# A change to a kernel

A Trainium2 kernel in Tile for eight cores. Each change is traced through the code before it is run; then its result is given, and at the end why.

## The inputs

From the reference program:

~~~python
kernel_name = 'mk_seq_postln_d1_jaxref_r8_2254fb'
~~~

The reference program's inputs, by name, type and shape, before any split over the cores:

~~~text
L0_attn_x: bfloat16 [2, 1024, 128]
L0_attn_in_w: bfloat16 [128, 512]
L0_attn_conv_w: bfloat16 [256, 1, 4]
L0_attn_conv_b: bfloat16 [256]
L0_attn_x_proj_w: bfloat16 [256, 96]
L0_attn_dt_w: bfloat16 [64, 256]
L0_attn_dt_b: bfloat16 [256]
L0_attn_A_log: bfloat16 [256, 16]
L0_attn_D: bfloat16 [256]
L0_attn_out_w: bfloat16 [256, 128]
L0_attn_norm_w: bfloat16 [128]
L0_ffn_centroids: bfloat16 [8, 128]
L0_ffn_ln_g: bfloat16 [8, 128]
L0_ffn_ln_b: bfloat16 [8, 128]
L0_ffn_w1: bfloat16 [8, 128, 512]
L0_ffn_b1: bfloat16 [8, 512]
L0_ffn_w2: bfloat16 [8, 512, 128]
L0_ffn_b2: bfloat16 [8, 128]
~~~

## The kernel

This version passes the check below.

~~~python
import math
import concourse.bass as bass
from concourse import mybir
AF = mybir.ActivationFunctionType
ALU = mybir.AluOpType
GROUP = [list(range(8))]
EPS = 1e-5
NEG = -1e30
def input_shard_spec():
    return {
        "L0_attn_x": ("core_a", None, None),
        "L0_attn_dt_w": (None, "core_b"),
        "L0_attn_dt_b": ("core_b",),
        "L0_attn_A_log": ("core_b", "hbm"),
        "L0_attn_D": ("core_b",),
    }
def kernel(tc, ins, outs):
    nc = tc.nc
    ctx = []
    def enter(cm):
        v = cm.__enter__()
        ctx.append(cm)
        return v
    try:
        body(tc, nc, ins, outs, enter)
    finally:
        for cm in reversed(ctx):
            cm.__exit__(None, None, None)
def body(tc, nc, ins, outs, enter):
    bf, fh, f32 = mybir.dt.bfloat16, mybir.dt.float16, mybir.dt.float32
    I = lambda n: ins["L0_attn_" + n]
    F = lambda n: ins["L0_ffn_" + n]
    out = outs[0]
    V, G, S, T = nc.vector, nc.gpsimd, nc.scalar, nc.tensor
    cst = enter(tc.sbuf_pool(name="cst", bufs=1))
    wk = enter(tc.sbuf_pool(name="wk", bufs=2))
    pA = enter(tc.psum_pool(name="pA", bufs=4))
    pB = enter(tc.psum_pool(name="pB", bufs=2))
    pY = enter(tc.psum_pool(name="pY", bufs=1))
    pO = enter(tc.psum_pool(name="pO", bufs=1))
    dr = enter(tc.tile_pool(name="dr", bufs=1, space=bass.MemoryType.DRAM))
    def C(name, shape, dt=f32):
        return cst.tile(shape, dt, name=name)
    def PA(shape=(128, 512), dt=f32):
        return pA.tile(list(shape), dt, name="a", tag="a")
    xq = C("xq", [128, 8, 128], bf)
    yr = [C(f"yr{c}", [128, 8, 64], bf) for c in range(2)]
    ev = [C(f"ev{c}", [128, 8, 128], bf) for c in range(2)]
    cc = enter(tc.collective(replica_groups=GROUP, shared_outs=[xq[:], yr[0][:], yr[1][:], ev[0][:], ev[1][:]], sems=5))
    enter(tc.manual_schedule())
    def a2a(dst, src, sem):
        i = cc.remote_dma_broadcast_einops(dst[:], src, remote_sem=cc.sems[sem], rearrange="R p S f -> S p R f")
        cc.wait_inc(cc.sems[sem], i, acquire=[dst[:]])
    xr = [C(f"xr{c}", [128, 4, 128], bf) for c in range(2)]
    xsrc = I("x")[0].rearrange("(c p a) d -> c p a d", c=2, a=4)
    win = C("win", [128, 512], bf)
    cvb = C("cvb", [128, 256, 4], bf)
    nw = C("nw", [128, 1], bf)
    cb = C("cb", [128, 2], bf)
    xpw = C("xpw", [128, 2, 96], bf)
    dtw = C("dtw", [64, 128], bf)
    dtb = C("dtb", [1, 128], bf)
    alog = C("alog", [128, 8], bf)
    xs = C("xs", [128, 8, 128], bf)
    outw = C("outw", [128, 2, 128], bf)
    w1 = C("w1", [128, 8, 512], bf)
    w2 = C("w2", [128, 8, 4, 128], bf)
    glc = C("glc", [24, 128], bf)
    b1x = C("b1x", [33, 512], bf)
    b2 = C("b2", [8, 128], bf)
    Dv = C("Dv", [128, 1], bf)
    ld = nc.sync.dma_start
    ld(out=xr[0][:], in_=xsrc[0])
    ld(out=win[:], in_=I("in_w")[:, :])
    ld(out=cvb[:].rearrange("p d k -> p (d k)"), in_=I("conv_w")[:, :, :].rearrange("d o k -> o (d k)").to_broadcast([128, 1024]))
    S.dma_start(out=nw[:], in_=I("norm_w")[:].unsqueeze(1))
    ld(out=xpw[:], in_=I("x_proj_w")[:, :].rearrange("(k p) j -> p k j", k=2))
    ld(out=dtw[:], in_=I("dt_w")[:, :])
    ld(out=xr[1][:], in_=xsrc[1])
    ld(out=cb[:], in_=I("conv_b")[:].rearrange("(k p) -> p k", k=2))
    ld(out=dtb[:], in_=I("dt_b")[:].unsqueeze(0))
    ld(out=alog[:], in_=I("A_log")[:, :])
    ld(out=glc[16:24, :], in_=F("centroids")[:, :])
    ld(out=w1[:], in_=F("w1")[:, :, :].rearrange("e d f -> d e f"))
    ld(out=outw[:], in_=I("out_w")[:, :].rearrange("(h p) d -> p h d", h=2))
    ld(out=Dv[:], in_=I("D")[:].unsqueeze(1))
    ld(out=xs[:].rearrange("p s d -> p (s d)"), in_=I("x")[0].rearrange("(p s) d -> p (s d)", s=8))
    ld(out=b2[:], in_=F("b2")[:, :])
    S.preload_act_table_set("silu_and_others")
    zz = C("zz", [128, 512], bf)
    V.memset(zz[:], 0.0)
    id32 = C("id32", [128, 128], f32)
    G.memset(id32[:], 0.0)
    G.affine_select(out=id32[:], in_=id32[:], compare_op=ALU.not_equal, fill=1.0, base=0,
                    pattern=[[-1, 128]], channel_multiplier=1)
    ones = C("ones", [1, 512], fh)
    pw = C("pw", [128, 4], f32)
    hT = C("hT", [128, 1027], fh)
    kc = C("kc", [128, 4], f32)
    V.memset(pw[:], -0.5)
    V.memset(hT[:, 0:3], 0.0)
    V.memset(kc[:, 0:1], EPS * EPS)
    V.memset(kc[:, 1:2], EPS)
    V.memset(kc[:, 2:3], math.log(2.0))
    V.memset(kc[:, 3:4], 1.0)
    idb = C("idb", [128, 128], bf)
    idh = C("idh", [128, 128], fh)
    rhx = C("rhx", [128, 144], bf)
    V.tensor_copy(idh[:], id32[:])
    V.tensor_copy(idb[:], id32[:])
    pob = pO.tile([128, 512], f32, name="po")
    def fill(n, a=144):
        for i in range(n):
            T.matmul(pob[:, a:512], lhsT=zz[:, 0:128], rhs=zz[:, a:512], start=True, stop=True)
    def filla(n):
        w = PA()
        for i in range(n):
            T.matmul(w[:], lhsT=zz[:, 0:128], rhs=zz[:], start=True, stop=True)
    V.memset(b1x[:], 0.0)
    fill(4, 0)
    dve_pid = V.partition_id()
    dhV, nhV = (dve_pid // 2) % 2, dve_pid % 2
    sp_pid = nc.sync.partition_id()
    nhS = sp_pid % 2
    wc = C("wc", [128, 4, 256], fh)
    cb32 = C("cb32", [128, 2])
    nw32 = C("nw32", [128, 1])
    wres = C("wres", [128, 128], fh)
    Dd = C("Dd", [128, 128], fh)
    An = C("An", [128, 8])
    u = C("u", [128, 2, 1024], fh)
    uf = u[:].rearrange("p k t -> p (k t)")
    sres = C("sres", [128, 2, 512], f32)
    BT = C("BT", [128, 8, 8], fh)
    duT = C("duT", [128, 8, 128], fh)
    dlt = C("dlt", [128, 1024], f32)
    st = [C(f"st{n}", [128, 1024], bf) for n in range(8)]
    Cbc = [C(f"Cbc{c}", [128, 8, 512], fh) for c in range(2)]
    fr = [dict() for _ in range(2)]
    def stats(c):
        ssq = wk.tile([128, 4], f32, name="ssq")
        junk = wk.tile([128, 2, 128], f32, name="junk")
        junk2 = wk.tile([128, 2, 128], f32, name="junk2")
        for a in range(2):
            S.activation(junk[:, a, :], xr[c][:, a, :], AF.Square, accum_out=ssq[:, a:a + 1])
        for a in range(2, 4):
            V.scalar_tensor_tensor(out=junk2[:, a - 2, :], in0=xr[c][:, a, :], scalar=1.0, in1=xr[c][:, a, :],
                                   op0=ALU.mult, op1=ALU.mult, accum_out=ssq[:, a:a + 1])
        fr[c]["ssq"] = ssq
    def rfac(c):
        ssq = fr[c]["ssq"]
        ms = wk.tile([128, 4], f32, name="ms")
        G.tensor_scalar(out=ms[:], in0=ssq[:], scalar1=1.0 / 128, scalar2=EPS, op0=ALU.mult, op1=ALU.add)
        rr = wk.tile([128, 4], fh, name="rr")
        G.tensor_tensor(out=rr[:], in0=ms[:], in1=pw[:], op=ALU.pow)
        fr[c]["rr"] = rr
    def trans(c):
        tp = PA((128, 4, 128), bf)
        for a in range(4):
            T.transpose(tp[:, a, :], xr[c][:, a, :], idb[:])
        xt = wk.tile([128, 4, 128], fh, name="xt")
        S.copy(xt[:], tp[:])
        fr[c]["xt"] = xt
    def rbc(c):
        rb = PA((128, 4, 128))
        for a in range(4):
            T.matmul(rb[:, a, :], lhsT=fr[c]["rr"][:, a:a + 1].to_broadcast([128, 128]), rhs=idh[:], start=True, stop=True)
        fr[c]["rb"] = rb
    def hmul(c):
        V.tensor_tensor(out=hT[:, 3 + c * 512:3 + (c + 1) * 512].rearrange("d (p a) -> d a p", a=4),
                        in0=fr[c]["xt"][:], in1=fr[c]["rb"][:], op=ALU.mult)
    def conv_mm(c, m, ks):
        if ks[0] == 0:
            fr[c]["up", m] = PA()
        up = fr[c]["up", m]
        for k in ks:
            T.matmul(up[:], lhsT=wc[:, k, m * 128:(m + 1) * 128], rhs=hT[:, c * 512 + k:c * 512 + k + 512],
                     start=(k == 0), stop=(k == 3))
    def conv_act(c, m):
        S.activation(u[:, m, c * 512:(c + 1) * 512], fr[c]["up", m][:], AF.Silu, bias=cb32[:, m:m + 1])
    def conv(c, m):
        conv_mm(c, m, range(4))
        conv_act(c, m)
    def res_mm(c):
        rp = PA()
        T.matmul(rp[:], lhsT=wres[:], rhs=hT[:, 3 + c * 512:3 + (c + 1) * 512], start=True, stop=True)
        fr[c]["rp"] = rp
    def res_act(c):
        S.activation(sres[:, c, :], fr[c]["rp"][:], AF.Silu)
    pj = [dict() for _ in range(2)]
    wdt = C("wdt", [128, 2, 128], fh)
    def prep_dt():
        xpt = PA((64, 2, 128), bf)
        for k in range(2):
            T.transpose(xpt[:, k, :], xpw[:, k, 0:64], idb[:])
        xT = C("xpT", [64, 2, 128], bf)
        S.copy(xT[:], xpt[:])
        fr[0]["xpT"] = xT
    def prep_wdt():
        xT = fr[0]["xpT"]
        wp = PA((128, 2, 128))
        for k in range(2):
            T.matmul(wp[:, k, :], lhsT=xT[:, k, :], rhs=dtw[:], start=True, stop=True)
        fr[0]["wp"] = wp
    def wdt_copy():
        V.tensor_copy(wdt[:], fr[0]["wp"][:])
    def load_w2():
        ld(out=w2[:].rearrange("p e k d -> p e (k d)"), in_=F("w2")[:, :, :].rearrange("e (p k) d -> p e (k d)", k=4))
    def proj_b(c):
        pb = PA((128, 4, 16))
        for t in range(4):
            for k in range(2):
                T.matmul(pb[:, t, :], lhsT=u[:, k, c * 512 + t * 128:c * 512 + (t + 1) * 128], rhs=xpw[:, k, 64:80],
                         start=(k == 0), stop=(k == 1))
        pj[c]["pb"] = pb
    def bcopy(c):
        V.tensor_copy(BT[:, 4 * c:4 * c + 4, :], pj[c]["pb"][:, :, bass.ds(nhV * 8, 8)])
    def proj_c(c):
        pc = PA((16, 512))
        for k in range(2):
            T.matmul(pc[:], lhsT=xpw[:, k, 80:96], rhs=u[:, k, c * 512:(c + 1) * 512], start=(k == 0), stop=(k == 1))
        pj[c]["pc"] = pc
    def ccopy(c, eng):
        cs = wk.tile([16, 512], fh, name="cs")
        (V.tensor_copy if eng is V else S.copy)(cs[:], pj[c]["pc"][:])
        scr = dr.tile([16, 512], fh, name=f"scr{c}")
        nc.sync.dma_start(out=scr[:], in_=cs[:])
        for hf in range(2):
            nc.sync.dma_start(out=Cbc[c][:, 4 * hf:4 * hf + 4, :],
                              in_=scr[bass.ds(nhS * 8 + 4 * hf, 4), :].unsqueeze(0).to_broadcast([128, 4, 512]))
    def proj_x(c):
        px = PA()
        T.matmul(px[:], lhsT=dtb[:], rhs=ones[:], start=True, stop=False)
        for k in range(2):
            T.matmul(px[:], lhsT=wdt[:, k, :], rhs=u[:, k, c * 512:(c + 1) * 512], start=False, stop=(k == 1))
        pj[c]["px"] = px
        for nm, dt in (("ab", f32), ("ex", f32), ("ln", f32), ("du", fh)):
            pj[c][nm] = wk.tile([128, 512], dt, name=nm)
    ALL = slice(0, 512)
    HALF = [slice(0, 256), slice(256, 512)]
    def pabs(c, eng, h=ALL):
        px, ab = pj[c]["px"], pj[c]["ab"]
        if eng is V:
            V.tensor_scalar(out=ab[:, h].bitcast(mybir.dt.uint32), in0=px[:, h].bitcast(mybir.dt.uint32), scalar1=0x7FFFFFFF, scalar2=None, op0=ALU.bitwise_and)
        else:
            S.activation(ab[:, h], px[:, h], AF.Abs)
    def sp_ex(c, h=ALL):
        S.activation(pj[c]["ex"][:, h], pj[c]["ab"][:, h], AF.Exp, scale=-1.0)
    def sp_ln(c, h=ALL):
        S.activation(pj[c]["ln"][:, h], pj[c]["ex"][:, h], AF.Ln, bias=1.0)
    def delta(c, h=ALL):
        V.scalar_tensor_tensor(out=dlt[:, c * 512 + h.start:c * 512 + h.stop], in0=pj[c]["px"][:, h], scalar=0.0,
                               in1=pj[c]["ln"][:, h], op0=ALU.max, op1=ALU.add)
    def dmul(c, h=ALL):
        sl = slice(c * 512 + h.start, c * 512 + h.stop)
        V.tensor_tensor(out=pj[c]["du"][:, h], in0=dlt[:, sl], in1=uo[:, sl], op=ALU.mult)
    def dutr(c, ts=range(4)):
        du = pj[c]["du"]
        if ts[0] == 0:
            pj[c]["pt"] = PA((128, 4, 128), fh)
        pt = pj[c]["pt"]
        for t in ts:
            T.transpose(pt[:, t, :], du[:, t * 128:(t + 1) * 128], idh[:])
    def ducopy(c, t0=0, t1=4):
        V.tensor_copy(duT[:, 4 * c + t0:4 * c + t1, :], pj[c]["pt"][:, t0:t1, :])
    uo = C("uo", [128, 1024], fh)
    def uown(c):
        V.tensor_copy(uo[:, c * 512:(c + 1) * 512], uf[:, bass.ds(dhV * 1024 + c * 512, 512)])
    dgs = {}
    def diag(c, n):
        d = wk.tile([128, 4, 128], fh, name="dg", bufs=8)
        G.affine_select(out=d[:], in_=BT[:, 4 * c:4 * c + 4, n].unsqueeze(2).to_broadcast([128, 4, 128]),
                        compare_op=ALU.is_equal, fill=0.0, base=0, pattern=[[0, 4], [-1, 128]], channel_multiplier=1)
        dgs[c, n] = d
    dAs, bds = {}, {}
    def expA(c, n):
        d = wk.tile([128, 512], f32, name="dA", bufs=9)
        S.activation(d[:], dlt[:, c * 512:(c + 1) * 512], AF.Exp, scale=An[:, n:n + 1])
        dAs[c, n] = d
    def bdm(c, n, ts=range(4)):
        if ts[0] == 0:
            bds[c, n] = pB.tile([128, 512], f32, name="bd")
        bd = bds[c, n]
        for t in ts:
            T.matmul(bd[:, t * 128:(t + 1) * 128], lhsT=duT[:, 4 * c + t, :], rhs=dgs[c, n][:, t, :], start=True, stop=True)
    def scan(c, n):
        V.tensor_tensor_scan(out=st[n][:, c * 512:(c + 1) * 512], data0=dAs[c, n][:], data1=bds[c, n][:],
                             initial=(0.0 if c == 0 else st[n][:, 511:512]), op0=ALU.mult, op1=ALU.add)
    ys = [None, None]
    def cmul(c, n, eng):
        sc = wk.tile([128, 512], bf, name="sc", bufs=6)
        eng.tensor_tensor(out=sc[:], in0=st[n][:, c * 512:(c + 1) * 512], in1=Cbc[c][:, n, :], op=ALU.mult)
        scs[c, n] = sc
    def ymm(c, n):
        if n == 0:
            ys[c] = pY.tile([128, 512], f32, name="y")
        T.matmul(ys[c][:], lhsT=idb[:], rhs=scs.pop((c, n))[:], start=(n == 0), stop=(n == 7))
    scs = {}
    def ymd(c):
        T.matmul(ys[c][:], lhsT=Dd[:], rhs=uo[:, c * 512:(c + 1) * 512], start=False, stop=False)
    def gate(c):
        yg = wk.tile([128, 8, 64], bf, name="yg")
        V.tensor_tensor(out=yg[:], in0=ys[c][:].rearrange("d (j s) -> d s j", s=8),
                        in1=sres[:, c, :].rearrange("d (j s) -> d s j", s=8), op=ALU.mult)
        a2a(yr[c], yg[:], 1 + c)
    MB = C("MB", [128, 2, 512], bf)
    glT = C("glT", [128, 24])
    iot = C("iot", [128, 8], mybir.dt.uint32)
    LM = C("LM", [128, 8, 128], bf)
    CE = C("CE", [33, 8, 32], bf)
    ohs = [C(f"oh{c}", [128, 4, 32], bf) for c in range(2)]
    owx = C("owx", [128, 2, 144], bf)
    xqT = C("xqT", [128, 2, 128], bf)
    avg = C("avg", [128, 128], f32)
    def consts_late():
        G.iota(iot[:], pattern=[[1, 8]], base=0, channel_multiplier=0)
        G.memset(CE[0:32], 1.0)
        G.affine_select(out=CE[0:32], in_=CE[0:32], compare_op=ALU.is_equal, fill=0.0, base=0,
                        pattern=[[-1, 8], [1, 32]], channel_multiplier=0)
        G.affine_select(out=CE[0:32], in_=CE[0:32], compare_op=ALU.is_equal, fill=0.0, base=0,
                        pattern=[[0, 8], [-1, 32]], channel_multiplier=1)
        G.memset(CE[32:33], NEG)
        G.affine_select(out=CE[32:33], in_=CE[32:33], compare_op=ALU.not_equal, fill=0.0, base=0,
                        pattern=[[-1, 8], [1, 32]], channel_multiplier=0)
        for o in ohs:
            G.memset(o[:], 0.0)
        G.memset(avg[:], 1.0 / 128)
    def loads_pool():
        G.dma_start(out=glc[0:8, :], in_=F("ln_g")[:, :])
        G.dma_start(out=glc[8:16, :], in_=F("ln_b")[:, :])
        G.dma_start(out=b1x[0:8, :], in_=F("b1")[:, :])
    def prep_gl():
        gp = PA((128, 24), bf)
        T.transpose(gp[:], glc[:], idb[0:24, 0:24])
        V.tensor_copy(glT[:], gp[:])
    def lmask():
        lf = LM[:].rearrange("p e c -> p (e c)")
        for g in range(2):
            V.tensor_copy(lf[:, 516 * g:516 * g + 484:161], glT[:, 8 + 4 * g:12 + 4 * g])
    def mb_mm(g, js):
        if js[0] < 0:
            pj[0]["mb", g] = PA()
        mp = pj[0]["mb", g]
        for j in js:
            if j < 0:
                T.matmul(mp[:], lhsT=CE[:, 4 * g:4 * g + 4, :], rhs=b1x[:], start=True, stop=False)
            else:
                T.matmul(mp[:], lhsT=LM[:, 4 * g + j, :], rhs=w1[:, 4 * g + j, :], start=False, stop=(j == 3))
    def mb_act(g, eng):
        (V.tensor_copy if eng is V else S.copy)(MB[:, g, :], pj[0]["mb", g][:])
    pa = {}
    def prep_aff1():
        mp = PA((128, 8))
        T.matmul(mp[:], lhsT=avg[:], rhs=glT[:, 16:24], start=True, stop=True)
        ot = PA((128, 2, 128), bf)
        for h in range(2):
            T.transpose(ot[:, h, :], outw[:, h, :], idb[:])
        pa["mp"], pa["ot"] = mp, ot
    def prep_affv():
        c2 = C("c2", [128, 8])
        V.tensor_tensor(out=c2[:], in0=glT[:, 16:24], in1=pa["mp"][:], op=ALU.subtract)
        pa["c2"] = c2
    def prep_affo():
        oT = C("oT", [128, 2, 128])
        S.copy(oT[:], pa["ot"][:])
        pa["oT"] = oT
    def prep_aff2a():
        oc = PA((128, 2, 8))
        for h in range(2):
            T.matmul(oc[:, h, :], lhsT=pa["oT"][:, h, :], rhs=pa["c2"][:], start=True, stop=True)
        pa["ocp"] = oc
    def prep_aff2():
        oc = pa["ocp"]
        ocs = C("ocs", [128, 2, 8])
        S.copy(ocs[:], oc[:])
        pa["oc"] = ocs
    def prep_aff3():
        c2, oc = pa["c2"], pa["oc"]
        c22 = C("c22", [128, 8])
        G.tensor_copy(owx[:, :, 128:136], oc[:])
        G.tensor_scalar(out=c22[:], in0=c2[:], scalar1=2.0, scalar2=1.0, op0=ALU.mult, op1=ALU.mult)
        G.tensor_copy(rhx[:, 128:136], c22[:])
        G.tensor_tensor(out=rhx[:, 136:144], in0=c22[:], in1=rhx[:, 128:136], op=ALU.subtract)
        G.tensor_tensor(out=owx[:, :, 136:144], in0=oc[:], in1=owx[:, :, 128:136], op=ALU.subtract)
    def prep_aff0():
        G.tensor_scalar(out=Dd[:], in0=id32[:], scalar1=Dv[:, 0:1], scalar2=0.5, op0=ALU.mult, op1=ALU.mult)
        G.tensor_scalar(out=rhx[:, 0:128], in0=id32[:], scalar1=2.0, scalar2=1.0, op0=ALU.mult, op1=ALU.mult)
        G.tensor_copy(owx[:, :, 0:128], outw[:])
    w1g = C("w1g", [128, 8, 512], bf)
    def prep_w1g(e):
        S.mul(w1g[:, e, :], w1[:, e, :], glT[:, e:e + 1])
    def prep_x():
        xp = PA((128, 2, 128), bf)
        for b in range(2):
            T.transpose(xp[:, b, :], xq[:, 4 * b, :], idb[:])
        pa["xp"] = xp
    def prep_xa():
        S.copy(xqT[:], pa["xp"][:])
    def tail(c):
        po = pob[:, 0:144]
        for q in range(5):
            for b in range(2):
                ob = po[64 * b:64 * b + 64, :]
                if q == 0:
                    T.matmul(ob, lhsT=xqT[:, b, 64 * c:64 * c + 64], rhs=rhx[:], start=True, stop=False)
                else:
                    T.matmul(ob, lhsT=yr[c][:, 4 * b + q - 1, :], rhs=owx[:, (q - 1) // 2, :], start=False, stop=(q == 4))
        yield 0
        bs = wk.tile([128, 6], f32, name="bs")
        V.bn_stats(out=bs[:], in_=po[:, 0:128])
        af = wk.tile([128, 8], f32, name="af")
        V.tensor_reduce(out=af[:], in_=po[:, 128:144].rearrange("p (t e) -> p e t", t=2), axis=mybir.AxisListType.X, op=ALU.add)
        mv = wk.tile([128, 2], f32, name="mv")
        V.bn_aggr(out=mv[:], in_=bs[:])
        rs = wk.tile([128, 4], f32, name="rs")
        S.activation(rs[:, 0:1], mv[:, 1:2], AF.Ln, scale=1.0 + EPS, bias=kc[:, 0:1])
        S.activation(rs[:, 1:2], rs[:, 0:1], AF.Exp, scale=-0.5)
        mx = wk.tile([128, 8], f32, name="mx")
        V.max(out=mx[:], in_=af[:])
        ix = wk.tile([128, 8], mybir.dt.uint32, name="ix")
        V.max_index(out=ix[:], in_max=mx[:], in_values=af[:])
        oh = ohs[c]
        xn = wk.tile([128, 128], bf, name="xn")
        def onehot():
            V.tensor_tensor(out=oh[:, :, 0:8], in0=iot[:].unsqueeze(1).to_broadcast([128, 4, 8]),
                            in1=ix[:, 0:1].unsqueeze(1).to_broadcast([128, 4, 8]), op=ALU.is_equal)
        if c == 0:
            onehot()
            yield 1
            nb = wk.tile([128, 1], f32, name="nb")
            V.scalar_tensor_tensor(out=nb[:], in0=mv[:, 0:1], scalar=-1.0, in1=rs[:, 1:2], op0=ALU.mult, op1=ALU.mult)
            S.activation(xn[:], po[:, 0:128], AF.Identity, scale=rs[:, 1:2], bias=nb[:])
        else:
            yield 1
            V.tensor_scalar(out=xn[:], in0=po[:, 0:128], scalar1=mv[:, 0:1], scalar2=rs[:, 1:2], op0=ALU.subtract, op1=ALU.mult)
            onehot()
        yield 2
        tp = PA((128, 128), bf)
        T.transpose(tp[:], xn[:], idb[:])
        xnT = wk.tile([128, 128], bf, name="xnT")
        S.copy(xnT[:], tp[:])
        to = PA((128, 128), bf)
        T.transpose(to[:], oh[:].rearrange("p a b -> p (a b)"), idb[:])
        ohT = wk.tile([128, 128], bf, name="ohT")
        if c == 0:
            S.copy(ohT[:], to[:])
        else:
            V.tensor_copy(ohT[:], to[:])
        S.activation(rs[:, 2:3], mv[:, 1:2], AF.Ln, bias=kc[:, 1:2])
        S.activation(rs[:, 3:4], rs[:, 2:3], AF.Exp, scale=-0.5, bias=kc[:, 2:3])
        yield 3
        hs = {}
        def zmask(es, zs):
            for k in range(4):
                for e, zp in zip(es, zs):
                    j = e % 4
                    T.matmul(zp[:, k, :], lhsT=MB[32 * j:32 * j + 32, e // 4, k::4], rhs=ohT[32 * j:32 * j + 32, :],
                             start=(k == 0), stop=False)
        def zmain(es, zs, dve):
            for e, zp in zip(es, zs):
                for k in range(4):
                    T.matmul(zp[:, k, :], lhsT=w1g[:, e, k::4], rhs=xnT[:], start=False, stop=(k == 3))
                h = wk.tile([128, 4, 128], bf, name="h", bufs=9)
                if e in dve:
                    V.tensor_scalar(out=h[:], in0=zp[:], scalar1=0.0, scalar2=None, op0=ALU.max)
                else:
                    S.activation(h[:], zp[:], AF.Relu)
                hs[e] = h
        fps = {}
        def first():
            fps[0] = pY.tile([128, 512], f32, name="y")[:, 0:128]
            T.matmul(fps[0], lhsT=ohT[0:8, :], rhs=b2[:], start=True, stop=False)
        def second(e):
            for k in range(4):
                T.matmul(fps[0], lhsT=hs[e][:, k, :], rhs=w2[:, e, k, :], start=False, stop=(e == 7 and k == 3))
        al = wk.tile([128, 4], f32, name="al")
        x2 = wk.tile([128, 128], f32, name="x2")
        alp = wk.tile([128, 2], f32, name="alp")
        def alpha1():
            V.tensor_scalar(out=al[:, 0:1], in0=mx[:, 0:1], scalar1=rs[:, 3:4], scalar2=-160.0, op0=ALU.mult, op1=ALU.max)
            V.tensor_scalar(out=x2[:], in0=po[:, 0:128], scalar1=mv[:, 0:1], scalar2=rs[:, 3:4], op0=ALU.subtract, op1=ALU.mult)
        def alpha2():
            S.activation(al[:, 1:2], al[:, 0:1], AF.Exp, scale=-0.5)
            V.tensor_scalar(out=alp[:, 0:1], in0=al[:, 1:2], scalar1=1.0, scalar2=None, op0=ALU.add)
            V.reciprocal(alp[:, 1:2], alp[:, 0:1])
        z1 = [PA((128, 4, 128)) for _ in range(4)]
        if c == 0:
            zmask(range(0, 4), z1)
            yield 35
            zmain(range(0, 4), z1, ())
            yield 4
            alpha1()
            alpha2()
            yield 5
            z2 = [PA((128, 4, 128)) for _ in range(4)]
            zmask(range(4, 8), z2)
            zmain(range(4, 8), z2, ())
            yield 6
            first()
            for e in range(8):
                second(e)
        else:
            alpha1()
            zmask(range(0, 4), z1)
            zmain(range(0, 4), z1, (1, 3))
            alpha2()
            yield 4
            first()
            z2 = [pB.tile([128, 4, 128], f32, name="bd") for _ in range(2)]
            z2 += [pob[:, :].rearrange("p (k t) -> p k t", k=4), PA((128, 4, 128))]
            zmask((4, 5, 6, 7), z2)
            zmain((4, 5, 6, 7), z2, (5, 7))
            for e in range(8):
                second(e)
        yield 7
        o = wk.tile([128, 128], f32, name="o")
        V.scalar_tensor_tensor(out=o[:], in0=fps[0], scalar=alp[:, 1:2], in1=x2[:], op0=ALU.mult, op1=ALU.add)
        bs2 = wk.tile([128, 6], f32, name="bs2")
        V.bn_stats(out=bs2[:], in_=o[:])
        mv2 = wk.tile([128, 2], f32, name="mv2")
        V.bn_aggr(out=mv2[:], in_=bs2[:])
        yield 8
        r2 = wk.tile([128, 2], f32, name="r2")
        S.activation(r2[:, 0:1], mv2[:, 1:2], AF.Ln, bias=kc[:, 1:2])
        S.activation(r2[:, 1:2], r2[:, 0:1], AF.Exp, scale=-0.5)
        on = wk.tile([128, 128], bf, name="on")
        V.tensor_scalar(out=on[:], in0=o[:], scalar1=mv2[:, 0:1], scalar2=r2[:, 1:2], op0=ALU.subtract, op1=ALU.mult)
        i = cc.remote_dma_broadcast_einops(ev[c][:], on[:], remote_sem=cc.sems[3 + c], repeat="R p f -> S p R f")
        cc.wait_inc(cc.sems[3 + c], i, acquire=[ev[c][:]])
        dst = out[:, c * 512:(c + 1) * 512, :].rearrange("b (j s) d -> b j (s d)", s=8)
        nc.sync.dma_start(out=dst, in_=ev[c][:].rearrange("p r d -> p (r d)"))
        yield 9
    stats(0)
    loads_pool()
    trans(0)
    fill(4, 0)
    rfac(0)
    V.memset(ones[:], 1.0)
    V.memset(b1x[32:33, :], 1.0)
    V.tensor_copy(nw32[:], nw[:])
    wcm = lambda m: V.scalar_tensor_tensor(
        out=wc[:, :, 128 * m:128 * m + 128], in0=cvb[:, 128 * m:128 * m + 128, :].rearrange("p d k -> p k d"), scalar=nw32[:, 0:1],
        in1=win[:, 128 * m:128 * m + 128].unsqueeze(1).to_broadcast([128, 4, 128]), op0=ALU.mult, op1=ALU.mult)
    wcm(0)
    prep_dt()
    rbc(0)
    hmul(0)
    trans(1)
    prep_wdt()
    V.tensor_copy(cb32[:], cb[:])
    wcm(1)
    fill(1, 0)
    wdt_copy()
    stats(1)
    consts_late()
    rfac(1)
    V.memset(LM[:], 0.0)
    conv(0, 0)
    conv(0, 1)
    prep_gl()
    uown(0)
    lmask()
    S.preload_act_table_set("natural_log_exp_and_others")
    proj_x(0)
    rbc(1)
    A, B = HALF
    pabs(0, V, A)
    pabs(0, V, B)
    S.activation(An[:], alog[:], AF.Exp)
    sp_ex(0, A)
    sp_ex(0, B)
    sp_ln(0, A)
    sp_ln(0, B)
    proj_b(0)
    bcopy(0)
    proj_c(0)
    ccopy(0, S)
    prep_aff1()
    prep_affo()
    hmul(1)
    G.tensor_scalar(out=An[:], in0=An[:], scalar1=-1.0, scalar2=1.0, op0=ALU.mult, op1=ALU.mult)
    for n in range(8):
        diag(0, n)
    fill(2)
    delta(0, A)
    delta(0, B)
    dmul(0, A)
    dmul(0, B)
    conv_mm(1, 0, (0, 1, 2, 3))
    dutr(0, (0, 1))
    dutr(0, (2, 3))
    fill(2)
    prep_affv()
    V.tensor_scalar(out=wres[:], in0=win[:, bass.ds(dhV * 128 + 256, 128)], scalar1=nw32[:, 0:1], scalar2=None, op0=ALU.mult)
    ducopy(0, 0, 2)
    ducopy(0, 2, 4)
    for n in range(6):
        expA(0, n)
    bdm(0, 0, (0, 1))
    bdm(0, 0, (2, 3))
    bdm(0, 1)
    prep_aff2a()
    S.preload_act_table_set("silu_and_others")
    load_w2()
    a2a(xq, xs[:], 0)
    scan(0, 0)
    conv_act(1, 0)
    conv_mm(1, 1, (0, 1))
    bdm(0, 2)
    conv_mm(1, 1, (2, 3))
    conv_act(1, 1)
    scan(0, 1)
    res_mm(0)
    res_act(0)
    res_mm(1)
    res_act(1)
    prep_aff2()
    scan(0, 2)
    bdm(0, 3)
    S.preload_act_table_set("natural_log_exp_and_others")
    bdm(0, 4)
    proj_x(1)
    proj_b(1)
    proj_c(1)
    scan(0, 3)
    bdm(0, 5)
    prep_aff0()
    cmul(0, 0, G)
    cmul(0, 2, G)
    scan(0, 4)
    ymm(0, 0)
    mb_mm(0, (-1, 0, 1))
    bdm(0, 6)
    mb_mm(0, (2, 3))
    cmul(0, 3, G)
    bcopy(1)
    uown(1)
    pabs(1, V)
    sp_ex(1)
    sp_ln(1)
    expA(0, 6)
    ccopy(1, S)
    expA(0, 7)
    mb_act(0, S)
    scan(0, 5)
    ymm(0, 2)
    ymd(0)
    ymm(0, 3)
    bdm(0, 7)
    diag(1, 0)
    cmul(0, 4, G)
    diag(1, 1)
    delta(1)
    cmul(0, 1, V)
    dmul(1)
    ymm(0, 1)
    prep_x()
    cmul(0, 5, G)
    ymm(0, 4)
    dutr(1)
    prep_xa()
    expA(1, 0)
    scan(0, 6)
    cmul(0, 6, G)
    diag(1, 2)
    prep_aff3()
    for n in range(3, 8):
        diag(1, n)
    fill(3)
    ducopy(1)
    scan(0, 7)
    for n in range(1, 5):
        expA(1, n)
    bdm(1, 0)
    ymm(0, 5)
    fill(2)
    bdm(1, 1)
    ymm(0, 6)
    cmul(0, 7, V)
    ymm(0, 7)
    fill(2)
    for n in range(5, 8):
        expA(1, n)
    mb_mm(1, (-1, 0, 1, 2, 3))
    mb_act(1, S)
    for e in range(5):
        prep_w1g(e)
    t0 = tail(0)
    scan(1, 0)
    gate(0)
    bdm(1, 2)
    scan(1, 1)
    bdm(1, 3)
    fill(2)
    cmul(1, 0, G)
    cmul(1, 1, V)
    scan(1, 2)
    bdm(1, 4)
    ymm(1, 0)
    next(t0)
    ymm(1, 1)
    ymd(1)
    cmul(1, 2, G)
    scan(1, 3)
    cmul(1, 3, G)
    bdm(1, 5)
    filla(2)
    ymm(1, 2)
    next(t0)
    prep_w1g(5)
    scan(1, 4)
    bdm(1, 6)
    ymm(1, 3)
    cmul(1, 4, G)
    next(t0)
    prep_w1g(6)
    next(t0)
    prep_w1g(7)
    filla(1)
    scan(1, 5)
    bdm(1, 7)
    next(t0)
    next(t0)
    cmul(1, 5, G)
    ymm(1, 4)
    scan(1, 6)
    cmul(1, 6, G)
    ymm(1, 5)
    scan(1, 7)
    ymm(1, 6)
    cmul(1, 7, V)
    ymm(1, 7)
    gate(1)
    next(t0)
    next(t0)
    next(t0)
    t1 = tail(1)
    next(t1)
    filla(6)
    next(t1)
    next(t1)
    next(t1)
    next(t0)
    next(t1)
    next(t0)
    for _ in t1:
        pass
    next(t0, None)
~~~

## The check

Each version is built for the chip and then run in the instruction-level simulator with its race detector on. The run must end, and the outputs must be finite and agree with the reference within bounds. A version can fail by a data race, a semaphore race, a deadlock, NaN or inf, wrong values, a read of memory that it has not written, or a refusal by the build. The simulator fills memory that was never written with NaN and refuses most reads of bytes that still belong to an earlier tile. Tile gives a tile its slot at its first write; tiles of one tag take their slots in the order in which the code first writes them, while other ready work may be reordered; a deadlock over slots is found when the kernel is built.

## Change 1, to the kernel above

~~~diff
--- before.py
+++ after.py
@@ -71,22 +71,25 @@
     Dv = C("Dv", [128, 1], bf)
     ld = nc.sync.dma_start
     ld(out=xr[0][:], in_=xsrc[0])
-    ld(out=win[:], in_=I("in_w")[:, :])
-    ld(out=cvb[:].rearrange("p d k -> p (d k)"), in_=I("conv_w")[:, :, :].rearrange("d o k -> o (d k)").to_broadcast([128, 1024]))
     S.dma_start(out=nw[:], in_=I("norm_w")[:].unsqueeze(1))
+    ld(out=win[:, 0:256], in_=I("in_w")[:, 0:256])
+    for m in range(2):
+        ld(out=cvb[:, 128 * m:128 * m + 128, :].rearrange("p d k -> p (d k)"),
+           in_=I("conv_w")[128 * m:128 * m + 128, :, :].rearrange("d o k -> o (d k)").to_broadcast([128, 512]))
     ld(out=xpw[:], in_=I("x_proj_w")[:, :].rearrange("(k p) j -> p k j", k=2))
     ld(out=dtw[:], in_=I("dt_w")[:, :])
+    ld(out=cb[:], in_=I("conv_b")[:].rearrange("(k p) -> p k", k=2))
     ld(out=xr[1][:], in_=xsrc[1])
-    ld(out=cb[:], in_=I("conv_b")[:].rearrange("(k p) -> p k", k=2))
     ld(out=dtb[:], in_=I("dt_b")[:].unsqueeze(0))
     ld(out=alog[:], in_=I("A_log")[:, :])
     ld(out=glc[16:24, :], in_=F("centroids")[:, :])
-    ld(out=w1[:], in_=F("w1")[:, :, :].rearrange("e d f -> d e f"))
+    ld(out=win[:, 256:512], in_=I("in_w")[:, 256:512])
     ld(out=outw[:], in_=I("out_w")[:, :].rearrange("(h p) d -> p h d", h=2))
     ld(out=Dv[:], in_=I("D")[:].unsqueeze(1))
+    ld(out=w1[:], in_=F("w1")[:, :, :].rearrange("e d f -> d e f"))
     ld(out=xs[:].rearrange("p s d -> p (s d)"), in_=I("x")[0].rearrange("(p s) d -> p (s d)", s=8))
     ld(out=b2[:], in_=F("b2")[:, :])
-    S.preload_act_table_set("silu_and_others")
+    S.preload_act_table_set("natural_log_exp_and_others")
     zz = C("zz", [128, 512], bf)
     V.memset(zz[:], 0.0)
     id32 = C("id32", [128, 128], f32)
@@ -99,6 +102,7 @@
     kc = C("kc", [128, 4], f32)
     V.memset(pw[:], -0.5)
     V.memset(hT[:, 0:3], 0.0)
+    V.memset(ones[:], 1.0)
     V.memset(kc[:, 0:1], EPS * EPS)
     V.memset(kc[:, 1:2], EPS)
     V.memset(kc[:, 2:3], math.log(2.0))
@@ -106,6 +110,7 @@
     idb = C("idb", [128, 128], bf)
     idh = C("idh", [128, 128], fh)
     rhx = C("rhx", [128, 144], bf)
+    V.memset(b1x[:], 0.0)
     V.tensor_copy(idh[:], id32[:])
     V.tensor_copy(idb[:], id32[:])
     pob = pO.tile([128, 512], f32, name="po")
@@ -116,7 +121,6 @@
         w = PA()
         for i in range(n):
             T.matmul(w[:], lhsT=zz[:, 0:128], rhs=zz[:], start=True, stop=True)
-    V.memset(b1x[:], 0.0)
     fill(4, 0)
     dve_pid = V.partition_id()
     dhV, nhV = (dve_pid // 2) % 2, dve_pid % 2
@@ -137,50 +141,55 @@
     st = [C(f"st{n}", [128, 1024], bf) for n in range(8)]
     Cbc = [C(f"Cbc{c}", [128, 8, 512], fh) for c in range(2)]
     fr = [dict() for _ in range(2)]
-    def stats(c):
+    def stats(c, na):
         ssq = wk.tile([128, 4], f32, name="ssq")
-        junk = wk.tile([128, 2, 128], f32, name="junk")
-        junk2 = wk.tile([128, 2, 128], f32, name="junk2")
-        for a in range(2):
-            S.activation(junk[:, a, :], xr[c][:, a, :], AF.Square, accum_out=ssq[:, a:a + 1])
-        for a in range(2, 4):
-            V.scalar_tensor_tensor(out=junk2[:, a - 2, :], in0=xr[c][:, a, :], scalar=1.0, in1=xr[c][:, a, :],
-                                   op0=ALU.mult, op1=ALU.mult, accum_out=ssq[:, a:a + 1])
+        junk = wk.tile([128, 4, 128], f32, name="junk")
+        for a in range(4):
+            if a < na:
+                S.activation(junk[:, a, :], xr[c][:, a, :], AF.Square, accum_out=ssq[:, a:a + 1])
+            else:
+                V.scalar_tensor_tensor(out=junk[:, a, :], in0=xr[c][:, a, :], scalar=1.0, in1=xr[c][:, a, :],
+                                       op0=ALU.mult, op1=ALU.mult, accum_out=ssq[:, a:a + 1])
         fr[c]["ssq"] = ssq
     def rfac(c):
         ssq = fr[c]["ssq"]
         ms = wk.tile([128, 4], f32, name="ms")
-        G.tensor_scalar(out=ms[:], in0=ssq[:], scalar1=1.0 / 128, scalar2=EPS, op0=ALU.mult, op1=ALU.add)
         rr = wk.tile([128, 4], fh, name="rr")
-        G.tensor_tensor(out=rr[:], in0=ms[:], in1=pw[:], op=ALU.pow)
+        if c == 0:
+            S.activation(ms[:], ssq[:], AF.Ln, scale=1.0 / 128, bias=kc[:, 1:2])
+            S.activation(rr[:], ms[:], AF.Exp, scale=-0.5)
+        else:
+            G.tensor_scalar(out=ms[:], in0=ssq[:], scalar1=1.0 / 128, scalar2=EPS, op0=ALU.mult, op1=ALU.add)
+            G.tensor_tensor(out=rr[:], in0=ms[:], in1=pw[:], op=ALU.pow)
         fr[c]["rr"] = rr
     def trans(c):
         tp = PA((128, 4, 128), bf)
         for a in range(4):
             T.transpose(tp[:, a, :], xr[c][:, a, :], idb[:])
+        fr[c]["tp"] = tp
+    def xcopy(c):
         xt = wk.tile([128, 4, 128], fh, name="xt")
-        S.copy(xt[:], tp[:])
+        S.mul(xt[:], fr[c]["tp"][:], nw32[:, 0:1])
         fr[c]["xt"] = xt
     def rbc(c):
         rb = PA((128, 4, 128))
         for a in range(4):
             T.matmul(rb[:, a, :], lhsT=fr[c]["rr"][:, a:a + 1].to_broadcast([128, 128]), rhs=idh[:], start=True, stop=True)
         fr[c]["rb"] = rb
-    def hmul(c):
-        V.tensor_tensor(out=hT[:, 3 + c * 512:3 + (c + 1) * 512].rearrange("d (p a) -> d a p", a=4),
-                        in0=fr[c]["xt"][:], in1=fr[c]["rb"][:], op=ALU.mult)
-    def conv_mm(c, m, ks):
-        if ks[0] == 0:
+    def hmul(c, p0=0, p1=128):
+        V.tensor_tensor(out=hT[:, 3 + c * 512 + 4 * p0:3 + c * 512 + 4 * p1].rearrange("d (p a) -> d a p", a=4),
+                        in0=fr[c]["xt"][:, :, p0:p1], in1=fr[c]["rb"][:, :, p0:p1], op=ALU.mult)
+    ALL = slice(0, 512)
+    HALF = [slice(0, 256), slice(256, 512)]
+    def conv_mm(c, m, ks=range(4), h=ALL):
+        if ("up", m) not in fr[c]:
             fr[c]["up", m] = PA()
         up = fr[c]["up", m]
         for k in ks:
-            T.matmul(up[:], lhsT=wc[:, k, m * 128:(m + 1) * 128], rhs=hT[:, c * 512 + k:c * 512 + k + 512],
+            T.matmul(up[:, h], lhsT=wc[:, k, m * 128:(m + 1) * 128], rhs=hT[:, c * 512 + k + h.start:c * 512 + k + h.stop],
                      start=(k == 0), stop=(k == 3))
-    def conv_act(c, m):
-        S.activation(u[:, m, c * 512:(c + 1) * 512], fr[c]["up", m][:], AF.Silu, bias=cb32[:, m:m + 1])
-    def conv(c, m):
-        conv_mm(c, m, range(4))
-        conv_act(c, m)
+    def conv_act(c, m, h=ALL):
+        S.activation(u[:, m, c * 512 + h.start:c * 512 + h.stop], fr[c]["up", m][:, h], AF.Silu, bias=cb32[:, m:m + 1])
     def res_mm(c):
         rp = PA()
         T.matmul(rp[:], lhsT=wres[:], rhs=hT[:, 3 + c * 512:3 + (c + 1) * 512], start=True, stop=True)
@@ -236,8 +245,6 @@
         pj[c]["px"] = px
         for nm, dt in (("ab", f32), ("ex", f32), ("ln", f32), ("du", fh)):
             pj[c][nm] = wk.tile([128, 512], dt, name=nm)
-    ALL = slice(0, 512)
-    HALF = [slice(0, 256), slice(256, 512)]
     def pabs(c, eng, h=ALL):
         px, ab = pj[c]["px"], pj[c]["ab"]
         if eng is V:
@@ -325,6 +332,7 @@
         for o in ohs:
             G.memset(o[:], 0.0)
         G.memset(avg[:], 1.0 / 128)
+        G.memset(LM[:], 0.0)
     def loads_pool():
         G.dma_start(out=glc[0:8, :], in_=F("ln_g")[:, :])
         G.dma_start(out=glc[8:16, :], in_=F("ln_b")[:, :])
@@ -530,40 +538,44 @@
         dst = out[:, c * 512:(c + 1) * 512, :].rearrange("b (j s) d -> b j (s d)", s=8)
         nc.sync.dma_start(out=dst, in_=ev[c][:].rearrange("p r d -> p (r d)"))
         yield 9
-    stats(0)
+    A, B = HALF
+    stats(0, 2)
     loads_pool()
     trans(0)
+    V.tensor_copy(nw32[:], nw[:])
+    xcopy(0)
     fill(4, 0)
     rfac(0)
-    V.memset(ones[:], 1.0)
-    V.memset(b1x[32:33, :], 1.0)
-    V.tensor_copy(nw32[:], nw[:])
-    wcm = lambda m: V.scalar_tensor_tensor(
-        out=wc[:, :, 128 * m:128 * m + 128], in0=cvb[:, 128 * m:128 * m + 128, :].rearrange("p d k -> p k d"), scalar=nw32[:, 0:1],
-        in1=win[:, 128 * m:128 * m + 128].unsqueeze(1).to_broadcast([128, 4, 128]), op0=ALU.mult, op1=ALU.mult)
+    rbc(0)
+    def wcm(m):
+        V.tensor_tensor(out=wc[:, :, 128 * m:128 * m + 128], in0=cvb[:, 128 * m:128 * m + 128, :].rearrange("p d k -> p k d"),
+                        in1=win[:, 128 * m:128 * m + 128].unsqueeze(1).to_broadcast([128, 4, 128]), op=ALU.mult)
+    S.preload_act_table_set("silu_and_others")
     wcm(0)
+    wcm(1)
+    hmul(0, 0, 64)
+    hmul(0, 64, 128)
+    V.tensor_copy(cb32[:], cb[:])
     prep_dt()
-    rbc(0)
-    hmul(0)
+    conv_mm(0, 0, range(4), A)
+    conv_mm(0, 0, range(4), B)
+    conv_act(0, 0)
+    conv_mm(0, 1, range(4), A)
+    conv_act(0, 1, A)
+    conv_mm(0, 1, range(4), B)
+    conv_act(0, 1, B)
+    prep_wdt()
+    wdt_copy()
     trans(1)
-    prep_wdt()
-    V.tensor_copy(cb32[:], cb[:])
-    wcm(1)
-    fill(1, 0)
-    wdt_copy()
-    stats(1)
+    stats(1, 0)
+    G.memset(b1x[32:33, :], 1.0)
+    rfac(1)
     consts_late()
-    rfac(1)
-    V.memset(LM[:], 0.0)
-    conv(0, 0)
-    conv(0, 1)
     prep_gl()
     uown(0)
-    lmask()
     S.preload_act_table_set("natural_log_exp_and_others")
     proj_x(0)
     rbc(1)
-    A, B = HALF
     pabs(0, V, A)
     pabs(0, V, B)
     S.activation(An[:], alog[:], AF.Exp)
@@ -577,6 +589,7 @@
     ccopy(0, S)
     prep_aff1()
     prep_affo()
+    xcopy(1)
     hmul(1)
     G.tensor_scalar(out=An[:], in0=An[:], scalar1=-1.0, scalar2=1.0, op0=ALU.mult, op1=ALU.mult)
     for n in range(8):
@@ -591,7 +604,8 @@
     dutr(0, (2, 3))
     fill(2)
     prep_affv()
-    V.tensor_scalar(out=wres[:], in0=win[:, bass.ds(dhV * 128 + 256, 128)], scalar1=nw32[:, 0:1], scalar2=None, op0=ALU.mult)
+    V.tensor_scalar(out=wres[:], in0=win[:, bass.ds(dhV * 128 + 256, 128)], scalar1=1.0, scalar2=None, op0=ALU.mult)
+    lmask()
     ducopy(0, 0, 2)
     ducopy(0, 2, 4)
     for n in range(6):
@@ -612,11 +626,11 @@
     scan(0, 1)
     res_mm(0)
     res_act(0)
+    scan(0, 2)
+    bdm(0, 3)
     res_mm(1)
     res_act(1)
     prep_aff2()
-    scan(0, 2)
-    bdm(0, 3)
     S.preload_act_table_set("natural_log_exp_and_others")
     bdm(0, 4)
     proj_x(1)
@@ -627,6 +641,7 @@
     prep_aff0()
     cmul(0, 0, G)
     cmul(0, 2, G)
+    pabs(1, V)
     scan(0, 4)
     ymm(0, 0)
     mb_mm(0, (-1, 0, 1))
@@ -635,7 +650,6 @@
     cmul(0, 3, G)
     bcopy(1)
     uown(1)
-    pabs(1, V)
     sp_ex(1)
     sp_ln(1)
     expA(0, 6)
~~~

### Trace

1. The diff, hunk by hunk.
- Loads: `win` is split into columns 0:256 and 256:512, `cvb` into two halves, and `nw`, `cb`, `w1` move. The first preloaded table set changes.
- `ones` and `b1x` memsets move earlier on the vector engine. The `b1x[32:33]` fill moves to gpsimd, and so does the `LM` memset, into `consts_late`.
- `stats(c, na)`: one `junk` [128,4,128] replaces two [128,2,128]. `rfac(0)` uses Ln and Exp on the scalar engine.
- `trans` loses its copy and stores `fr[c]["tp"]`. The new `xcopy` multiplies by `nw32` into `xt`. This concerns tag "a" of `pA`, `bufs=4`.
- `hmul` takes a partial range, and `conv_mm`/`conv_act` take halves.
- Main order: `wcm` drops `nw32`, `wres` scales by 1.0, and `xcopy(1)` is called after `prep_affo()`. `lmask`, `res_mm(1)` and `pabs(1, V)` move.

2. Do the split loads still cover every byte? `ld(out=win[:, 0:256]...)` and `ld(out=win[:, 256:512]...)` cover 512 columns. `wcm(0)` and `wcm(1)` read 0:256. `wres` reads from `dhV * 128 + 256`, which gives 256:384 or 384:512, so the late half supplies it. `cvb` for m=0 is rows 0:128 and for m=1 is 128:256, each 128*4 = 512 values, matching `to_broadcast([128, 512])`. Covered.

3. Memsets: `ones` is filled before `proj_x(0)`. `b1x` is zeroed on the vector engine, then `loads_pool` writes rows 0:8, and `G.memset(b1x[32:33, :], 1.0)` fills row 32 with ones before `mb_mm(0, (-1, ...))`. These overlapping accesses are ones Tile tracks. `LM` is zeroed in `consts_late()`, ahead of `lmask()`, which overwrites the diagonal pieces. Gpsimd touches only SBUF here. No fault.

4. Arithmetic: is the norm weight applied exactly once? Before, `wc` and `wres` carried it. Now `S.mul(xt[:], fr[c]["tp"][:], nw32[:, 0:1])` puts it on the transposed x, where the partition is the feature d, and `hT` receives xt times rb. Both readers of `hT` (conv and res) use unweighted weights, so it enters once. `nw32` is copied before `xcopy(0)`. `rfac(0)` gives exp(-0.5 ln(ssq/128 + EPS)), with `kc[:, 1:2]` = EPS, which equals the former pow. `junk` is 4*128*4 = 2048 bytes, the same as 2*1024 before. Values agree.

5. Halved convolution: `hmul(0, 0, 64)` writes `hT` columns 3:259. `conv_mm(0, 0, range(4), A)` reads k:k+256, at most 3:259, with 0:3 memset. `B` reads up to 3+512 = 515, written by `hmul(0, 64, 128)` (259:515). The start flag of half B clears the bank's bits, but half A has already finished its four taps, and the Trainium skill's page on PSUM says only bits are cleared, not data. In `conv_act(0, 1, A)` followed by B matmuls on the same bank, two engines touch one tile, and Tile serializes same-bank pairs within a tensor. Closed.

6. Tag "a" has four banks. Does every tile get one? The first writes in code order, with last reads:
- `tp0`: `xcopy(0)`, at once.
- `rb0`: `hmul(0, ...)`, before the convolutions.
- `xpt`: the copy in `prep_dt`.
- `up00`, `up01`: their `conv_act` calls. `up01`, the fifth, takes a freed bank, for `tp0` has been read.
- `wp`: `wdt_copy()`.
- `tp1` from `trans(1)`: now only `xcopy(1)`, far below.
- `gp`: the copy in `prep_gl`.
- `px0` from `proj_x(0)`: `delta(0, A)` and `delta(0, B)`.
- `rb1` from `rbc(1)`: `hmul(1)`.
After `rbc(1)`, `tp1`, `px0` and `rb1` are live and one bank (that of `gp`) is reusable.

7. Continue with one reusable bank. `proj_b(0)` writes `pb` there, and `bcopy(0)` frees it on the vector engine. `proj_c(0)` writes `pc`, freed by `ccopy(0, S)` on the scalar engine. Then `prep_aff1()` does `mp = PA((128, 8))` and its matmul writes it, taking the fourth bank. `mp` is last read in `prep_affv()`, after `dutr(0, (2, 3))`. Live now: `tp1`, `px0`, `rb1`, `mp`, that is four of four.

8. The next lines are `ot = PA((128, 2, 128), bf)` and `T.transpose(ot[:, h, :], outw[:, h, :], idb[:])`, a fifth tile. Which reader could free a bank?
- `tp1`: `xcopy(1)` is on the scalar engine, after `S.copy(oT[:], pa["ot"][:])` of `prep_affo()`, which needs `ot`.
- `rb1`: `hmul(1)` on the vector engine needs `xt` from `xcopy(1)`.
- `px0`: `delta(0, ...)` follows `hmul(1)` on the vector engine.
- `mp`: `prep_affv()` follows `delta` on the vector engine.
Every route comes back to `ot`. The cycle is PE transpose of `ot` -> bank -> `xcopy(1)` -> scalar queue -> `oT` copy -> `ot`.

9. Can the order be loosened? `enter(tc.manual_schedule())` appears to keep the written order, and the Trainium skill's PSUM page states that the scalar and vector queues are strict FIFO. If ready work were reordered, `xcopy(1)` could go ahead of the `oT` copy, since `tp1` and `nw32` are ready. That is one escape, and the printed lines do not show it being taken. In the earlier version `trans(1)` copied `tp1` at once, so at `ot` only `px0`, `rb1` and `mp` were live: three, and the fourth bank served `ot`.

10. A strict round-robin assignment makes it no better: `pb`, four tiles after `tp1`, would need the bank of `tp1` while `xcopy(1)` sits behind `ccopy(0, S)`, which needs `pc`, which PE issues after `pb`. That is also a cycle.

11. Remaining moves: `res_mm(1)` after `scan(0, 2)` and `bdm(0, 3)` leaves `rp` read by the next `res_act`. `pabs(1, V)` before `scan(0, 4)` reads `px` after `proj_x(1)`. `lmask()` needs `glT` from `prep_gl()` and precedes `mb_mm`. None of these adds a cycle.

12. Weighing: values, writes and operands hold. The one fault is five tiles for four banks of tag "a" at `prep_aff1()`, because `tp1` now lives until `xcopy(1)`, written after the `ot` copy. In the written order it is certain, and a slot deadlock is found at build. The forecast is a deadlock, with a small remainder for a scheduler that moves `xcopy(1)` forward.

Verdict before the run: it deadlocks (chance of passing: 17 in 100).

### Result

The version deadlocked.

~~~text
concourse.bass_interp.DeadlockException: Deadlock detected!
Tile a_366 (needed by I-367, InstMatmult from kernel.py::365) is waiting for a slot of tag 'a' (without tag= or offset=, a tile's tag is its name) of pool 'pA' (bufs=4); all of that tag's slots are held by a_294, a_325, a_333, a_364.
If the tiles on a line above must be live at the same time, raise bufs= for their tag or give some of them another tag.
Core 0, ins I-368, InstMatmult from kernel.py::365 deadlocked waiting for instruction I-367, InstMatmult from kernel.py::365 to start in instruction I-368
Core 0, ins I-370, InstTensorCopy from kernel.py::373 deadlocked waiting for instruction I-368, InstMatmult from kernel.py::365 to complete in instruction I-370
Core 0, ins I-370, InstTensorCopy from kernel.py::373 deadlocked waiting for instruction I-367, InstMatmult from kernel.py::365 to complete in instruction I-370
Core 0, ins I-372, InstActivation from kernel.py::172 deadlocked waiting for instruction I-370, InstTensorCopy from kernel.py::373 to start in instruction I-372
Core 0, ins I-373, InstTensorTensor from kernel.py::180 deadlocked waiting for instruction I-372, InstActivation from kernel.py::172 to complete in instruction I-373
Core 0, ins I-391, InstMatmult from kernel.py::119 deadlocked waiting for instruction I-368, InstMatmult from kernel.py::365 to start in instruction I-391
Core 0, ins I-392, InstMatmult from kernel.py::119 deadlocked waiting for instruction I-391, InstMatmult from kernel.py::119 to start in instruction I-392
Core 0, ins I-393, InstTensorScalarPtr from kernel.py::259 deadlocked waiting for instruction I-373, InstTensorTensor from kernel.py::180 to start in instruction I-393
Core 0, ins I-394, InstTensorScalarPtr from kernel.py::259 deadlocked waiting for instruction I-393, InstTensorScalarPtr from kernel.py::259 to start in instruction I-394
Core 0, ins I-395, InstTensorTensor from kernel.py::263 deadlocked waiting for instruction I-393,
~~~

## Trying a fix

Step 8 found this fault: the refused a_366 is `ot`, the holders a_294, a_325, a_333, a_364 are `tp1`, `px0`, `rb1`, `mp`, and I-370 blocks I-372, `xcopy(1)`. The repair must queue `xcopy(1)` ahead of `oT`'s copy; placing it before `prep_aff1()` keeps it deferred.

~~~diff
--- before.py
+++ after.py
@@ -588,7 +588,7 @@
     proj_c(0)
     ccopy(0, S)
+    xcopy(1)
     prep_aff1()
     prep_affo()
-    xcopy(1)
     hmul(1)
     G.tensor_scalar(out=An[:], in0=An[:], scalar1=-1.0, scalar2=1.0, op0=ALU.mult, op1=ALU.mult)
~~~

`xcopy(1)` then waits only for `tp1`, `nw32` and the scalar queue up to `ccopy(0, S)`, so `tp1` frees its bank for `ot` and three tiles remain beside it. Later, `ocp` lives past `res_mm(1)`, but at most `up11`, `rp` and `ocp` need banks there; `px`, `pb`, `pc` and `mb` make four next. The remaining risk is a hidden fault in the moved loads, memsets or halved convolution, for which the printed lines give no sign. Chance of passing: 86 in 100.

The patched version passed the check.

The run confirms that queuing `xcopy(1)` before the `ot` transposes removes the deadlock, and that the later tiles of tag `a` also find slots; the patched version was not run on a chip. The patch cures the fault and gives up only the `oT` copy's place ahead of `xcopy(1)`. "The repair must queue" is too strong: copying `oT` on the vector engine would also leave `xcopy(1)` free to run.

## Why change 1 failed

The message gives the deciding rule: a tile waits until one of its tag's slots is free. In manual order a slot is therefore lost if the read that frees it stands, on its engine's queue, behind work that needs the slot. Before the change, `trans` did `S.copy(xt[:], tp[:])` itself, so at `ot` only three tiles were live.

On a chip. The build stops while the instructions are being ordered, so no program exists and nothing reaches a chip.

The trace in hindsight. The forecast of a deadlock was right. Steps 6 to 8 decided it, and their live list and ring hold.

Step 9 rested partly on a guess, that `manual_schedule` "appears to keep the written order". The message settles it for this pair: I-372 waits for I-370 to start. Step 10 weighed a round-robin assignment that did not occur, since `pb`, `pc` and `mp` were all placed while `a_294` was still held.

The patched version keeps the split loads, the norm weight in `xcopy`, the halved convolution and the moves of step 11, and the check found no fault in them together. The trace named no second fault.

To carry over. When a change splits a PSUM tile's producer from its evacuating copy, list the live tiles of that tag at each later first write up to the copy. Check whether the copy sits, on its engine's queue, behind an instruction that needs one of those later tiles.
